# Moving both layer-norm normalizations from ScalarE to VectorE, with bias tensors and their semaphores removed

A Trainium2 kernel in raw Bass, reviewed for correctness before it was run.

## The reference

~~~python
import numpy as np
import jax
import jax.numpy as jnp
def _softmax(x, axis=-1):
    return jax.nn.softmax(x, axis=axis)
def _gelu(x):
    return jax.nn.gelu(x, approximate=True)
def _silu(x):
    return jax.nn.silu(x)
def _sigmoid(x):
    return jax.nn.sigmoid(x)
def _layernorm(x, axis=-1, eps=1e-05):
    m = jnp.mean(x, axis=axis, keepdims=True)
    v = jnp.var(x, axis=axis, keepdims=True)
    return (x - m) / jnp.sqrt(v + eps)
def _scatter_add(tgt, idx, src, axis=0):
    return tgt.at[idx].add(src)
def _segment_sum(src, seg, n):
    return jax.ops.segment_sum(src, seg, n)
kernel_name = 'mk_flamingo_gated_d1_seqx_r8_a9c8e6'
def setup_inputs(seed: int=0):
    np.random.seed(seed)
    _w = jnp.asarray
    def _rec_inputs():
        import jax
        import jax.numpy as jnp
        _rk = jax.random.key(seed)
        x = -0.0003929 + 0.9999 * jax.random.normal(jax.random.fold_in(_rk, 1), (16, 128, 256), jnp.float32)
        _lenS = 128 - jax.random.randint(jax.random.fold_in(_rk, 7), (16,), 0, max(1, 128 // 4) + 1, jnp.int32)
        _lenS2 = 128 - jax.random.randint(jax.random.fold_in(_rk, 8), (16,), 0, max(1, 128 // 4) + 1, jnp.int32)
        _ctx_2048P = jax.random.normal(jax.random.fold_in(_rk, 11), (16, 16, 256), jnp.float32)
        _ctx_2048c = jax.random.dirichlet(jax.random.fold_in(_rk, 511), 0.3 * jnp.ones((16,), jnp.float32), (16, 128))
        _ctx_2048t = jnp.einsum('bsk,bkd->bsd', _ctx_2048c, _ctx_2048P)
        _ctx_2048t = _ctx_2048t * jax.lax.rsqrt(jnp.mean(jnp.square(_ctx_2048t)) + 1e-12) * 0.953939
        ctx_2048 = -0.000514642 + 1.00011 * (_ctx_2048t + 0.3 * jax.random.normal(jax.random.fold_in(_rk, 611), (16, 128, 256), jnp.float32))
        _g = jax.random.normal(jax.random.fold_in(_rk, 9001), (2, 1), jnp.float32)
        _g = jnp.sign(_g) * jnp.maximum(jnp.abs(_g), 1.0) + (_g == 0) * 1.0
        g_xattn = _g[0]
        g_ffn = _g[1]
        return (x, ctx_2048, g_xattn, g_ffn)
    x, ctx_2048, g_xattn, g_ffn = _rec_inputs()
    def _L0_xattn_setup():
        import jax, jax.numpy as jnp
        import numpy as np
        DIM = 256
        NHEADS = 32
        HEAD_DIM = DIM // NHEADS
        EPS = 1e-06
        def _rmsnorm(t):
            return t * jax.lax.rsqrt(jnp.mean(t * t, axis=-1, keepdims=True) + EPS)
        key = jax.random.key(seed)
        kx, kc, kq, kk, kv = jax.random.split(key, 5)
        x = jax.random.normal(kx, (2, 512, DIM), dtype=jnp.float32)
        context = jax.random.normal(kc, (2, 64, DIM), dtype=jnp.float32)
        std = 0.02
        Wq = jax.random.normal(kq, (DIM, DIM), dtype=jnp.float32) * std
        Wk = jax.random.normal(kk, (DIM, DIM), dtype=jnp.float32) * std
        Wv = jax.random.normal(kv, (DIM, DIM), dtype=jnp.float32) * std
        return {'x': x, 'context': context, 'Wq': Wq, 'Wk': Wk, 'Wv': Wv}
    _L0_xattn_all = _L0_xattn_setup()
    _L0_xattn_in = {k: v for k, v in _L0_xattn_all.items() if k in ('Wq', 'Wk', 'Wv')}
    del _L0_xattn_all
    def _L0_ffn_setup():
        import jax, jax.numpy as jnp
        import numpy as np
        DIM = 256
        HID = 704
        ZERO_POINT = 128.0
        def _qlinear(x, wq, scale):
            W = (wq.astype(jnp.float32) - ZERO_POINT) * scale[:, None]
            return jnp.einsum('bsd,hd->bsh', x, W)
        key = jax.random.key(seed)
        ks = jax.random.split(key, 7)
        B, S = (4, 256)
        sg = jax.random.uniform(ks[1], (HID,)) * (0.02 / np.sqrt(DIM)) + 0.0001
        su = jax.random.uniform(ks[3], (HID,)) * (0.02 / np.sqrt(DIM)) + 0.0001
        sd = jax.random.uniform(ks[5], (DIM,)) * (0.02 / np.sqrt(HID)) + 0.0001
        return {'x': jax.random.normal(ks[0], (B, S, DIM), dtype=jnp.float32), 'wq_gate': jax.random.randint(ks[2], (HID, DIM), 0, 32, dtype=jnp.int32), 's_gate': sg, 'wq_up': jax.random.randint(ks[4], (HID, DIM), 0, 32, dtype=jnp.int32), 's_up': su, 'wq_down': jax.random.randint(ks[6], (DIM, HID), 0, 32, dtype=jnp.int32), 's_down': sd}
    _L0_ffn_all = _L0_ffn_setup()
    _L0_ffn_in = {k: v for k, v in _L0_ffn_all.items() if k in ('wq_gate', 's_gate', 'wq_up', 's_up', 'wq_down', 's_down')}
    del _L0_ffn_all
    return {'x': x, 'ctx_2048': ctx_2048, 'g_xattn': g_xattn, 'g_ffn': g_ffn, 'L0_xattn_Wq': _L0_xattn_in['Wq'], 'L0_xattn_Wk': _L0_xattn_in['Wk'], 'L0_xattn_Wv': _L0_xattn_in['Wv'], 'L0_ffn_wq_gate': _L0_ffn_in['wq_gate'], 'L0_ffn_s_gate': _L0_ffn_in['s_gate'], 'L0_ffn_wq_up': _L0_ffn_in['wq_up'], 'L0_ffn_s_up': _L0_ffn_in['s_up'], 'L0_ffn_wq_down': _L0_ffn_in['wq_down'], 'L0_ffn_s_down': _L0_ffn_in['s_down']}
def reference(x, ctx_2048, g_xattn, g_ffn, L0_xattn_Wq, L0_xattn_Wk, L0_xattn_Wv, L0_ffn_wq_gate, L0_ffn_s_gate, L0_ffn_wq_up, L0_ffn_s_up, L0_ffn_wq_down, L0_ffn_s_down):
    import jax
    import jax.numpy as jnp
    def _L0_xattn_ref(x, context, Wq, Wk, Wv):
        import jax, jax.numpy as jnp
        import numpy as np
        DIM = 256
        NHEADS = 32
        HEAD_DIM = DIM // NHEADS
        EPS = 1e-06
        def _rmsnorm(t):
            return t * jax.lax.rsqrt(jnp.mean(t * t, axis=-1, keepdims=True) + EPS)
        b, n, _ = x.shape
        m = context.shape[1]
        q = x @ Wq.T
        k_raw = context @ Wk.T
        v_raw = context @ Wv.T
        q = q.reshape(b, n, NHEADS, HEAD_DIM).transpose(0, 2, 1, 3)
        kv = jnp.concatenate([k_raw, v_raw], axis=-1)
        kv = kv.reshape(b, m, NHEADS, HEAD_DIM, 2)
        k = kv[..., 0].transpose(0, 2, 1, 3)
        v = kv[..., 1].transpose(0, 2, 1, 3)
        q = _rmsnorm(q)
        k = _rmsnorm(k)
        scale = HEAD_DIM ** (-0.5)
        scores = jnp.einsum('bhnd,bhmd->bhnm', q, k) * scale
        attn = jax.nn.softmax(scores, axis=-1)
        out = jnp.einsum('bhnm,bhmd->bhnd', attn, v)
        return out.transpose(0, 2, 1, 3).reshape(b, n, NHEADS * HEAD_DIM)
    def _L0_ffn_ref(x, wq_gate, s_gate, wq_up, s_up, wq_down, s_down):
        import jax, jax.numpy as jnp
        import numpy as np
        DIM = 256
        HID = 704
        ZERO_POINT = 128.0
        def _qlinear(x, wq, scale):
            W = (wq.astype(jnp.float32) - ZERO_POINT) * scale[:, None]
            return jnp.einsum('bsd,hd->bsh', x, W)
        gate = _qlinear(x, wq_gate, s_gate)
        gate = jax.nn.silu(gate)
        up = _qlinear(x, wq_up, s_up)
        return _qlinear(gate * up, wq_down, s_down)
    x = x + jnp.tanh(g_xattn[0]) * _L0_xattn_ref(_layernorm(x, axis=-1), ctx_2048, L0_xattn_Wq, L0_xattn_Wk, L0_xattn_Wv)
    x = x + jnp.tanh(g_ffn[0]) * _L0_ffn_ref(_layernorm(x, axis=-1), L0_ffn_wq_gate, L0_ffn_s_gate, L0_ffn_wq_up, L0_ffn_s_up, L0_ffn_wq_down, L0_ffn_s_down)
    return x
_drawn_inputs = setup_inputs
def setup_inputs(seed=0):
    import zlib
    import numpy as np
    out = dict(_drawn_inputs(seed))
    spreads = {}
    factors = {'L0_ffn_s_gate': 8.0, 'L0_ffn_s_up': 8.0, 'L0_ffn_s_down': 8.0}
    for name, (base, spread) in spreads.items():
        noise = np.random.default_rng([zlib.crc32(name.encode()), seed]).standard_normal(out[name].shape)
        drawn = base * np.exp(spread * noise) if base else spread * noise
        out[name] = jnp.asarray(drawn.astype(out[name].dtype))
    for name, factor in factors.items():
        out[name] = (out[name] * factor).astype(out[name].dtype)
    return out
~~~

## The kernel before

This version passed the check below.

Parts that the change does not touch are left out, as marked.

~~~python
from contextlib import ExitStack
import concourse.bass as bass
from concourse import mybir
ALU = mybir.AluOpType
ACT = mybir.ActivationFunctionType
AX = mybir.AxisListType
F32 = mybir.dt.float32
F32R = mybir.dt.float32r
F16 = mybir.dt.float16
I32 = mybir.dt.int32
P = 128
HD = 8
LN_EPS = 1e-5
RMS_EPS = 1e-6
ZERO_POINT = 128.0
MID_SCALE = 0.375 ** 0.2
NEWTON_EXCESS = 0.001
START_SCALE = (0.5 * MID_SCALE / (1 - NEWTON_EXCESS)) ** (1 / 3)
START_BITS = 1593900416.0
ROOT_STEPS = 7
UNIT = 64.0
F32R_INTEGERS = 4096.0
BLOCK = 32
SLOTW = HD + 1
HEADS_PER_OCTET = 8
def build_program(nc, x, ctx, g_xattn, g_ffn, Wq, Wk, Wv, wq_gate, s_gate, wq_up, s_up, wq_down, s_down, out):
    B, S, D = x.shape
    HID = wq_gate.shape[0]
    H = D // HD
    KC = D // P
    NJ = -(-HID // P)
    LAST = HID - (NJ - 1) * P
    PAIRS = B // 2
    OCTETS = H // HEADS_PER_OCTET
    GROUPS = H // 4
    TOK = 2 * S
# ... lines 37 to 43 left out
    TASKS = ["turn0", "out0", "v0", "stackq0", "stackk0", "qk0", "ffn2", "ffn3", "ffn4", "ffn5", "turn1",
             "out1", "v1", "stackq1", "stackk1", "qk1", "turn2", "y0", "y1", "ffn0", "ffn1"]
    PREP = {"ffn2": 0, "ffn3": 1, "ffn4": 2, "ffn5": 3, "turn2": 4, "y0": 5, "y1": 6, "ffn0": 7, "ffn1": 8}
    NBANK = 3
# ... lines 48 to 57 left out
    FIRST, FIRST_STEADY, LAST_STEADY = -1, 2, PAIRS - 3
    def use(p, task):
        pos = TASKS.index(task)
        q = p if isinstance(p, int) else FIRST_STEADY
        n = sum(exists(i, t) for i in range(FIRST, q + 1) for k, t in enumerate(TASKS)
                if k % NBANK == pos % NBANK and (i < q or k <= pos))
        return pos % NBANK, n if isinstance(p, int) else n + len(TASKS) // NBANK * (p - FIRST_STEADY)
    BATCHES = ((0, 1), (1, 4), (4, B))
    def since(v, least):
        return v >= least if isinstance(v, int) else True
    with ExitStack() as stack:
        def sb(name, shape, dt=F32):
            return stack.enter_context(nc.sbuf_tensor(name, shape, dt))
        def sem(name):
            return stack.enter_context(nc.semaphore(name))
# ... lines 73 to 89 left out
        wide = sb("wide", [1, 1], I32)
        scales = sb("scales", [P, 3, NJ])
        half_gate = sb("half_gate", [P, NJ])
        down_scale = sb("down_scale", [P, D])
        gates = sb("gates", [P, 2])
        tanh_gates = sb("tanh_gates", [P, 2])
        ident = sb("ident", [P, P])
        ident16 = sb("ident16", [P, P], F16)
        x_stats = sb("x_stats", [P, B, 6])
        x_mean_var = sb("x_mean_var", [P, B, 2])
        x1_stats = sb("x1_stats", [P, 6])
        x1_mean_var = sb("x1_mean_var", [P, 2])
        x_bias = sb("x_bias", [P, B])
        x1_bias = sb("x1_bias", [P, 1])
        xn = sb("xn", [P, 2, D])
        x1n = sb("x1n", [P, 2, D])
        x_root = [sb(f"x_root_{part}", [P, B]) for part in ("in", "y", "xy", "v", "p")]
        root = [sb(f"root_{part}", [P, 2 * H + 1]) for part in ("in", "y", "xy", "v", "p")]
        root_in, root_y = root[0:2]
        xc_hi = sb("xc_hi", [P, 2, 2 * KC, P], F32R)
        xc_lo = sb("xc_lo", [P, 2, 2 * KC, P], F32R)
        squares = sb("squares", [P, 2 * D])
        qk_raw = sb("qk_raw", [P, 2 * H, HD])
        sums = sb("sums", [P, 2 * H])
        qk_unit = sb("qk_unit", [P, 2 * H, HD])
        qk_parts = sb("qk_parts", [P, 2 * H, 4, HD], F16)
# ... lines 116 to 131 left out
        score_ps = [stack.enter_context(nc.psum_tensor(f"score_ps{i}", [P, HEADS_PER_OCTET, P], F32)) for i in range(2)]
        pv_ps = stack.enter_context(nc.psum_tensor("pv_ps", [P, 512], F32))
        bank = [stack.enter_context(nc.psum_tensor(f"bank{i}", [P, 512], F32)) for i in range(NBANK)]
# ... lines 135 to 153 left out
        w_max_row_loaded = sem("w_max_row_loaded")
        w_turned = sem("w_turned")
        w_hi_ready = sem("w_hi_ready")
        w_lo_ready = sem("w_lo_ready")
        prep_hi = sem("prep_hi")
        filled = [sem(f"filled{i}") for i in range(NBANK)]
        drained = [sem(f"drained{i}") for i in range(NBANK)]
        ctx_turned = sem("ctx_turned")
        x_stats_ready = sem("x_stats_ready")
        x_mean_ready = sem("x_mean_ready")
        x_eps_added = sem("x_eps_added")
        x_root_steps = sem("x_root_steps")
        x_bias_ready = sem("x_bias_ready")
        x1_bias_ready = sem("x1_bias_ready")
        xn_ready = sem("xn_ready")
        stats2_ready = sem("stats2_ready")
        mean2_ready = sem("mean2_ready")
        x1n_ready = sem("x1n_ready")
        eps_added = sem("eps_added")
        root_in_ready = sem("root_in_ready")
        root_steps = sem("root_steps")
        xc_hi_ready = sem("xc_hi_ready")
        squares_ready = sem("squares_ready")
        sums_ready = sem("sums_ready")
        unit_ready = sem("unit_ready")
        qk_hi_ready = sem("qk_hi_ready")
# ... lines 180 to 194 left out
        result_ready = sem("result_ready")
        def tile_of(b):
            if isinstance(b, int):
                return x_all[:, b, :]
            return x_all[:, bass.ds(b, 1), :].rearrange("p a d -> p (a d)")
        def dram_tile(t, b):
            if isinstance(b, int):
                return t[b]
            return t[bass.ds(b, 1)].rearrange("a s d -> (a s) d")
        def w_transposed(m):
            return score_ps[m % 2][:, 0:4, :] if m < 2 else score_ps[0][:, 4:8, :]
        def head_view(n, part):
            per, first, count = ((3, 0, 8), (2, 24, 4))[part]
            return bass.AP(v_blocks, (n * H + first) * BLOCK,
                           [[2 * H * BLOCK, P], [per * BLOCK, count], [BLOCK + SLOTW, per], [1, HD]])
        def first_keys(quadrant):
# ... lines 211 to 230 left out
        def _(sp):
# ... lines 232 to 252 left out
            def iteration(p):
                for e in range(2):
# ... lines 255 to 270 left out
                    if e == 1 and (not isinstance(p, int) or p >= 2):
                        for k in range(2):
                            done = 2 * (p - 2) + k
                            sp.wait_ge(result_ready, done + 3)
                            sp.dma_start(dram_tile(out, done), tile_of(done)).then_inc(stored, 16)
            run(sp, iteration)
            sp.wait_ge(stored, 16 * B)
        @block.gpsimd
        def _(pool):
# ... lines 280 to 299 left out
            def split_qk(p, e):
# ... lines 301 to 304 left out
                nc.gpsimd.tensor_tensor(qk_parts[:, :, 1, :], qk_unit[:], qk_parts[:, :, 0, :],
                                        ALU.subtract).then_inc(qk_lo_ready, 1)
            def split_hidden(p, q, j):
                n = NJ * (p - q) + j
                pool.wait_ge(h_hi_ready, n + 1)
                r = rows(j)
                nc.gpsimd.tensor_tensor(h_lo[0:r, j, :], hidden[0:r, j % 3, :], h_hi[0:r, j, :].bitcast(F32),
                                        ALU.subtract).then_inc(h_lo_ready, 1)
            def add_attention(p, e):
                b = 2 * p + e - 1
                if has_tile(p, b):
                    k, n = use(p, f"out{e}")
                    pool.wait_ge(drained[k], n)
                    nc.gpsimd.tensor_tensor(tile_of(b), tile_of(b), attn[:], ALU.add).then_inc(x1_ready, 1)
            def add_y(p, e):
                if isinstance(p, int) and p == PAIRS + 1:
# ... lines 321 to 323 left out
                pool.wait_ge(drained[k], n)
                nc.gpsimd.tensor_tensor(y_sb[:, e, :], y_sb[:, e, :], down_scale[:], ALU.mult).then_inc(y_scaled, 1)
                pool.wait_ge(y_scaled, done + 1)
                nc.gpsimd.tensor_tensor(tile_of(done), tile_of(done), y_sb[:, e, :], ALU.add).then_inc(result_ready, 1)
            def qk_norm(p, e):
                b = 2 * p + e
                if not has_tile(p, b + 2):
                    return
                pool.wait_ge(root_steps, (ROOT_STEPS + 1) * (b + 3))
                k, m = use(p, f"qk{e}")
                pool.wait_ge(drained[k], m)
                if since(b, -1):
                    pool.wait_ge(qk_lo_ready, b + 2)
                nc.gpsimd.tensor_tensor(qk_unit[:], qk_raw[:], root_y[:, 0:2 * H].unsqueeze(2).to_broadcast([P, 2 * H, HD]),
                                        ALU.mult).then_inc(unit_ready, 1)
            def real(p, task):
                return here(p, task) and not (isinstance(p, int) and p == 0)
# ... lines 341 to 359 left out
        def _(act):
# ... lines 361 to 372 left out
            def convert_down():
                nc.scalar.activation(dn_raw[:], dn_int[:], ACT.Identity, bias=minus_zero_point[:]).then_inc(w_converted, 1)
            def exp_octet(p, e, t):
                b = 2 * p + e
# ... lines 377 to 382 left out
                nc.scalar.activation(probs[:, t % 2, :], score_ps[t % 2][:].rearrange("p h n -> p (h n)"),
                                     ACT.Exp, scale=float(HD) ** 0.5 / UNIT ** 2).then_inc(probs_ready, 1)
            def drain_pv(p, e):
                b = 2 * p + e
# ... lines 387 to 389 left out
            def drain_v(p, e):
# ... lines 391 to 401 left out
                src = bank[k][:, 24 * HD:D].rearrange("p (t i d) -> p t i d", i=2, d=HD)
                nc.scalar.activation(head_view(n, 1), src, ACT.Identity, scale=tanh_gates[:, 0:1]).then_inc(drained[k], 1)
            def turn_hi(p, e):
                b = 2 * p + e
# ... lines 406 to 425 left out
            def square(p, e):
                b = 2 * p + e
                if has_tile(p, b + 2):
                    k, m = use(p, f"qk{e}")
                    act.wait_ge(filled[k], m)
                    if since(b, -1):
                        act.wait_ge(sums_ready, b + 2)
                    nc.scalar.activation(squares[:], bank[k][:], ACT.Square).then_inc(squares_ready, 1)
            def copy_qk(p, e):
                b = 2 * p + e
                if has_tile(p, b + 2):
                    k, m = use(p, f"qk{e}")
                    act.wait_ge(filled[k], m)
                    if since(b, -1):
                        act.wait_ge(unit_ready, b + 2)
                    nc.scalar.copy(qk_raw[:].rearrange("p h d -> p (h d)"), bank[k][:]).then_inc(drained[k], 1)
            def normalize(p, e):
                b = 2 * p + e + 3
                if not has_tile(p, b):
                    return
                if isinstance(b, int):
                    batch = 1 + [b < last for first, last in BATCHES].index(True)
                    act.wait_ge(x_bias_ready, batch)
                    one = slice(b, b + 1)
                else:
                    one = bass.ds(b, 1)
                if since(b, 2):
                    k, m = use(p, "turn0") if e else use(p - 1, "turn1")
                    act.wait_ge(filled[k], m)
                nc.scalar.activation(xn[:, 1 - e, :], tile_of(b), ACT.Identity, bias=x_bias[:, one],
                                     scale=x_root[1][:, one]).then_inc(xn_ready, 1)
            def normalize2(p, e):
                b = 2 * p + e - 1
                if not has_tile(p, b):
                    return
                act.wait_ge(x1_bias_ready, b + 1)
                if since(b, 2):
                    k, m = use(p if e else p - 1, "turn2")
                    act.wait_ge(filled[k], m)
                nc.scalar.activation(x1n[:, 1 - e, :], tile_of(b), ACT.Identity, bias=x1_bias[:], scale=root_y[:, 2 * H:]).then_inc(x1n_ready, 1)
            def drain_y(p, e):
                task = f"y{e}"
                if not here(p, task):
                    return
                k, m = use(p, task)
                if isinstance(p, int) and p == 0:
                    prep(task, k, m)
                    return
                if isinstance(p, int) and p == PAIRS + 1:
                    return
                done = 2 * (p - 2) + e
                act.wait_ge(filled[k], m)
                act.wait_ge(result_ready, done + 1)
                nc.scalar.copy(y_sb[:, e, :], bank[k][:, 0:D]).then_inc(drained[k], 1)
            def tanh_chunk(p, q, j):
# ... lines 481 to 489 left out
                if isinstance(n, int) and n == 0:
                    act.wait_ge(scale_steps, 2)
                if since(n, 2):
                    act.wait_ge(silu2_ready, n - 1)
                r = rows(j)
                nc.scalar.activation(tanh_g[0:r, j % 2, :], bank[k][0:r, 0:TOK], ACT.Tanh,
                                     scale=half_gate[0:r, j:j + 1]).then_inc(tanh_g_ready, 1)
            def upper(p, q, j):
                task = f"ffn{j}"
# ... lines 499 to 516 left out
            def turn2_hi(p):
                if not here(p, "turn2"):
                    return
                k, m = use(p, "turn2")
                if isinstance(p, int) and p == 0:
                    prep("turn2", k, m)
                    return
                act.wait_ge(filled[k], m)
                nc.scalar.copy(x2_hi[:].rearrange("p c n -> p (c n)"), bank[k][:]).then_inc(x2_hi_ready, 1)
            def begin(p):
                first = isinstance(p, int) and p == FIRST
                drain_pv(p, 0)
                exp_octet(p, 0, 0)
                turn_hi(p, 0)
                if first:
                    upper_weight(2)
                    act.wait_ge(small_loaded, 16 * 7)
                    nc.scalar.activation(tanh_gates[:], gates[:], ACT.Tanh).then_inc(tanh_ready, 1)
                exp_octet(p, 0, 1)
                drain_v(p, 0)
                if not first:
                    normalize(p, 0)
                upper(p - 1, 1, 0)
                if isinstance(p, int) and p == PAIRS + 1:
                    tanh_chunk(p, 2, 2)
                upper(p - 1, 1, 1)
                stack_keys(p, 0)
            def iteration(p):
                first = isinstance(p, int) and p == FIRST
                square(p, 0)
                exp_octet(p, 0, 2)
                copy_qk(p, 0)
                if first:
                    normalize(p, 0)
                if not (isinstance(p, int) and p == PAIRS + 1):
                    tanh_chunk(p, 2, 2)
                tanh_chunk(p, 2, 3)
                exp_octet(p, 0, 3)
                upper(p, 2, 2)
                if isinstance(p, int) and p == PAIRS - 1:
                    normalize2(p, 0)
                tanh_chunk(p, 2, 4)
                if ending(p):
                    upper(p, 2, 3)
                drain_pv(p, 1)
                exp_octet(p, 1, 0)
                tanh_chunk(p, 2, 5)
                if isinstance(p, int) and p == PAIRS:
                    normalize2(p, 0)
                turn_hi(p, 1)
                exp_octet(p, 1, 1)
                if not ending(p):
                    upper(p, 2, 3)
                    normalize2(p, 0)
                upper(p, 2, 4)
                drain_v(p, 1)
                upper(p, 2, 5)
                if first:
                    convert_gate_up()
                    square(p, 1)
                    copy_qk(p, 1)
                    convert_down()
                    mask_first_keys()
                    normalize(p, 1)
                else:
                    stack_keys(p, 1)
                    normalize(p, 1)
                    square(p, 1)
                    copy_qk(p, 1)
                exp_octet(p, 1, 2)
                turn2_hi(p)
                drain_y(p, 0)
                exp_octet(p, 1, 3)
                if not (isinstance(p, int) and p == 0):
                    normalize2(p, 1)
                drain_y(p, 1)
                tanh_chunk(p, 1, 0)
                tanh_chunk(p, 1, 1)
                if isinstance(p, int) and p == 0:
                    normalize2(p, 1)
                begin(p + 1)
            upper_weight(0)
            normalize(-2, 1)
            upper_weight(1)
            begin(FIRST)
            run(act, iteration)
        @block.vector
        def _(dve):
            nc.vector.memset(root_in[:], 1.0)
            nc.vector.memset(weight_max[:], 0.0)
            nc.vector.memset(minus_zero_point[:], -ZERO_POINT).then_inc(minus_ready, 1)
            def root_chain(buffers, cols, count, before, first=1, last=ROOT_STEPS):
                r_in, y, xy, v, q = (b[:, cols] for b in buffers)
                stt = nc.vector.scalar_tensor_tensor
                steps = (
                    lambda: stt(out=xy, in0=r_in, scalar=-1.0, in1=y, op0=ALU.mult, op1=ALU.mult),
                    lambda: stt(out=v, in0=xy, scalar=1.0, in1=y, op0=ALU.mult, op1=ALU.mult),
                    lambda: stt(out=y, in0=v, scalar=3 * START_SCALE ** 2, in1=y, op0=ALU.add, op1=ALU.mult),
                    lambda: stt(out=xy, in0=r_in, scalar=1.0, in1=y, op0=ALU.mult, op1=ALU.mult),
                    lambda: stt(out=v, in0=xy, scalar=1.0, in1=y, op0=ALU.mult, op1=ALU.mult),
                    lambda: stt(out=q, in0=v, scalar=-10 / 3 * MID_SCALE ** 2, in1=v, op0=ALU.add, op1=ALU.mult),
                    lambda: stt(out=y, in0=q, scalar=5 * MID_SCALE ** 4, in1=y, op0=ALU.add, op1=ALU.mult),
                )
                for n in range(first, last + 1):
# ... lines 621 to 626 left out
            def x_means(i):
                first, last = BATCHES[i]
                dve.wait_ge(x_stats_ready, last)
                for b in range(first, last):
                    nc.vector.bn_aggr(x_mean_var[:, b, :], x_stats[:, b, :]).then_inc(x_mean_ready, 1)
                dve.wait_ge(x_mean_ready, last)
                nc.vector.tensor_scalar(x_root[0][:, first:last], x_mean_var[:, first:last, 1], LN_EPS, None,
                                        ALU.add).then_inc(x_eps_added, 1)
                dve.wait_ge(x_eps_added, i + 1)
                nc.vector.tensor_scalar(x_root[1][:, first:last].bitcast(I32), x_root[0][:, first:last].bitcast(I32), -0.5,
                                        START_BITS, ALU.mult, ALU.add).then_inc(x_root_steps, 1)
            def x_roots(i, first=1, last=ROOT_STEPS):
                root_chain(x_root, slice(*BATCHES[i]), x_root_steps, (ROOT_STEPS + 1) * i, first, last)
            def x_offsets(i):
                first, last = BATCHES[i]
                dve.wait_ge(x_root_steps, (ROOT_STEPS + 1) * (i + 1))
                nc.vector.scalar_tensor_tensor(out=x_bias[:, first:last], in0=x_mean_var[:, first:last, 0], scalar=-1.0,
                                               in1=x_root[1][:, first:last], op0=ALU.mult, op1=ALU.mult).then_inc(x_bias_ready, 1)
            def lower_weight(m):
                dve.wait_ge(w_hi_ready, m + 1)
                nc.vector.tensor_tensor(w_lo[:, :, m * D:(m + 1) * D], w_transposed(m).rearrange("p (k a) n -> p k (a n)", k=KC),
                                        w_hi[:, :, m * D:(m + 1) * D].bitcast(F32), ALU.subtract).then_inc(w_lo_ready, 1)
            x_statistics(0, 0, 1)
            x_means(0)
            x_roots(0)
            x_offsets(0)
            lower_weight(0)
            lower_weight(1)
            def wait_for_root_buffers(p, b):
                if has_tile(p, b - 1):
                    dve.wait_ge(stats2_ready, b)
                if since(b, -1) and has_tile(p, b + 1):
                    dve.wait_ge(unit_ready, b + 2)
                if since(b, 2):
                    dve.wait_ge(x1n_ready, b - 1)
            def root_inputs(p, e):
                b = 2 * p + e
                if not has_roots(p, b):
# ... lines 665 to 667 left out
                if has_tile(p, b - 1):
                    nc.vector.bn_aggr(x1_mean_var[:], x1_stats[:]).then_inc(mean2_ready, 1)
                    dve.wait_ge(mean2_ready, b)
                    nc.vector.tensor_scalar(root_in[:, 2 * H:], x1_mean_var[:, 1:2], LN_EPS, None, ALU.add).then_inc(root_in_ready, 1)
                if has_tile(p, b + 2):
                    dve.wait_ge(sums_ready, b + 3)
                    nc.vector.tensor_scalar(root_in[:, 0:2 * H], sums[:], HD * RMS_EPS, UNIT ** -2, ALU.add, ALU.mult).then_inc(eps_added, 1)
                if has_tile(p, b - 1):
                    dve.wait_ge(root_in_ready, b)
                if has_tile(p, b + 2):
                    dve.wait_ge(eps_added, b + 3)
                nc.vector.tensor_scalar(root_y[:].bitcast(I32), root_in[:].bitcast(I32), -0.5, START_BITS, ALU.mult,
                                        ALU.add).then_inc(root_steps, 1)
            def x1_offset(p, e):
                b = 2 * p + e
                if has_tile(p, b - 1):
                    dve.wait_ge(root_steps, (ROOT_STEPS + 1) * (b + 3))
                    nc.vector.scalar_tensor_tensor(out=x1_bias[:], in0=x1_mean_var[:, 0:1], scalar=-1.0, in1=root_y[:, 2 * H:],
                                                   op0=ALU.mult, op1=ALU.mult).then_inc(x1_bias_ready, 1)
            def roots(p, e, first, last):
                b = 2 * p + e
                if has_roots(p, b):
                    root_chain(root, slice(0, 2 * H + 1), root_steps, (ROOT_STEPS + 1) * (b + 2), first, last)
            def turn_lo(p, e):
                b = 2 * p + e
                if has_tile(p, b + 2):
                    k, m = use(p, f"turn{e}")
                    dve.wait_ge(filled[k], m)
                    dve.wait_ge(xc_hi_ready, b + 3)
                    nc.vector.tensor_tensor(xc_lo[:, e, :, :].rearrange("p a n -> p (a n)"), bank[k][:],
                                            xc_hi[:, e, :, :].rearrange("p a n -> p (a n)").bitcast(F32),
                                            ALU.subtract).then_inc(drained[k], 1)
            def sum_squares(p, e):
                b = 2 * p + e
# ... lines 702 to 706 left out
            def qk_upper(p, e):
# ... lines 708 to 710 left out
                dve.wait_ge(unit_ready, b + 3)
                if since(b, -1):
                    k, m = use(p, f"stackk{e}")
                    dve.wait_ge(filled[k], m)
                nc.vector.tensor_copy(qk_parts[:, :, 0, :], qk_unit[:]).then_inc(qk_hi_ready, 1)
            def qk_double(p, e):
# ... lines 717 to 721 left out
                W = HD // 2
# ... lines 723 to 762 left out
            def statistics2(p, e):
                b = 2 * p + e - 1
                if has_tile(p, b):
                    dve.wait_ge(x1_ready, b + 1)
                    nc.vector.bn_stats(x1_stats[:], tile_of(b)).then_inc(stats2_ready, 1)
            def gate(p, q, j):
                task = f"ffn{j}"
# ... lines 770 to 780 left out
                nc.vector.scalar_tensor_tensor(out=silu2[0:r, j % 2, :], in0=tanh_g[0:r, j % 2, :], scalar=1.0,
                                               in1=bank[k][0:r, 0:TOK], op0=ALU.add, op1=ALU.mult).then_inc(silu2_ready, 1)
            def up(p, q, j):
                task = f"ffn{j}"
# ... lines 785 to 790 left out
                if since(n, 3):
                    dve.wait_ge(h_lo_ready, n - 1 if j == 2 and not isinstance(p, int) else n - 2)
                nc.vector.scalar_tensor_tensor(out=hidden[0:r, j % 3, :], in0=silu2[0:r, j % 2, :], scalar=scales[0:r, 2, j:j + 1],
                                               in1=bank[k][0:r, TOK:2 * TOK], op0=ALU.mult, op1=ALU.mult).then_inc(drained[k], 1)
            def prep(task, k, m):
                part = PREP[task]
                dve.wait_ge(filled[k], m)
                dve.wait_ge(prep_hi, part + 1)
                if part < NJ:
                    r = rows(part)
                    nc.vector.tensor_tensor(gu_lo[:, part, :, :, 0:r],
                                            bank[k][:].rearrange("p (a c n) -> p a c n", a=2, c=KC)[:, :, :, 0:r],
                                            gu_hi[:, part, :, :, 0:r].bitcast(F32), ALU.subtract).then_inc(drained[k], 1)
                    return
                for a in range(2):
# ... lines 806 to 809 left out
            def turn2_lo(p):
# ... lines 811 to 818 left out
                nc.vector.tensor_tensor(x2_lo[:].rearrange("p c n -> p (c n)"), bank[k][:],
                                        x2_hi[:].rearrange("p c n -> p (c n)").bitcast(F32),
                                        ALU.subtract).then_inc(drained[k], 1)
            def prep_y(p, e):
                if isinstance(p, int) and p == 0:
                    prep(f"y{e}", *use(p, f"y{e}"))
            def add_last_pair():
                for e in range(2):
                    k, n = use(PAIRS + 1, f"y{e}")
                    dve.wait_ge(filled[k], n)
                    nc.vector.tensor_tensor(y_sb[:, e, :], bank[k][:, 0:D], down_scale[:], ALU.mult).then_inc(last_y_scaled, 1)
                for e in range(2):
                    done = B - 2 + e
                    dve.wait_ge(last_y_scaled, e + 1)
                    nc.vector.tensor_tensor(tile_of(done), tile_of(done), y_sb[:, e, :], ALU.add).then_inc(result_ready, 1)
            def scale_setup():
                dve.wait_ge(small_loaded, 16 * 7)
                for r, j0, j1 in ((P, 0, NJ - 1), (LAST, NJ - 1, NJ)):
                    nc.vector.tensor_scalar(half_gate[0:r, j0:j1], scales[0:r, 0, j0:j1], 0.5, None, ALU.mult).then_inc(scale_steps, 1)
                dve.wait_ge(scale_steps, 2)
                for r, j0, j1 in ((P, 0, NJ - 1), (LAST, NJ - 1, NJ)):
                    nc.vector.tensor_tensor(scales[0:r, 2, j0:j1], half_gate[0:r, j0:j1], scales[0:r, 1, j0:j1],
                                            ALU.mult).then_inc(scale_steps, 1)
                dve.wait_ge(tanh_ready, 1)
                nc.vector.tensor_scalar(down_scale[:], down_scale[:], tanh_gates[:, 1:2], None, ALU.mult).then_inc(scale_steps, 1)
            def widest_weight(part):
                dve.wait_ge(w_converted, 1)
                if part < 2:
                    nc.vector.tensor_reduce(weight_max[:, part:part + 1], gu_raw[:, part, 0:NJ - 1, :], AX.XY, ALU.max,
                                            apply_absolute_value=True).then_inc(w_max_steps, 1)
                    nc.vector.tensor_reduce(weight_max[0:LAST, 3 + part:4 + part], gu_raw[0:LAST, part, NJ - 1, :], AX.X, ALU.max,
                                            apply_absolute_value=True).then_inc(w_max_steps, 1)
                    return
                nc.vector.tensor_reduce(weight_max[:, 2:3], dn_raw[:], AX.XY, ALU.max, apply_absolute_value=True).then_inc(w_max_steps, 1)
                dve.wait_ge(w_max_steps, 5)
                nc.vector.tensor_reduce(weight_max[:, 5:6], weight_max[:, 0:5], AX.X, ALU.max).then_inc(w_max_steps, 1)
# ... lines 855 to 857 left out
                dve.wait_ge(w_max_steps, 7)
                nc.vector.tensor_scalar(wide[:], wide_max[:], F32R_INTEGERS, None, ALU.is_gt).then_inc(w_max_steps, 1)
            def begin(p):
                first = isinstance(p, int) and p == FIRST
                second = isinstance(p, int) and p == FIRST + 1
                out_reciprocal(p, 0)
                turn_lo(p, 0)
                if first:
                    lower_weight(2)
                    x_statistics(1, 1, 4)
                    x_means(1)
                    x_roots(1)
                    x_offsets(1)
                out_divide(p, 0)
                if second:
                    x_statistics(2, 10, B)
                stack_queries(p, 0)
                if second:
                    x_means(2)
                    widest_weight(0)
                if isinstance(p, int) and p == PAIRS:
                    gate(p, 2, 2)
                statistics2(p, 0)
            def iteration(p):
                first = isinstance(p, int) and p == FIRST
                second = isinstance(p, int) and p == FIRST + 1
                early = isinstance(p, int) and p == 0
                sum_squares(p, 0)
                root_inputs(p, 0)
                if isinstance(p, int) and p == PAIRS:
                    up(p, 2, 2)
                    roots(p, 0, 1, 2)
                    gate(p, 2, 3)
                    roots(p, 0, 3, 3)
                    up(p, 2, 3)
                    roots(p, 0, 4, 7)
                    x1_offset(p, 0)
                    gate(p, 2, 4)
                    up(p, 2, 4)
                elif second:
                    for n in range(1, ROOT_STEPS + 1):
                        roots(p, 0, n, n)
                        x_roots(2, n, n)
                    x_offsets(2)
                    gate(p, 2, 2)
                    gate(p, 2, 3)
                else:
                    roots(p, 0, 1, 5)
                    gate(p, 2, 2)
                    roots(p, 0, 6, 6)
                    up(p, 2, 2)
                    roots(p, 0, 7, 7)
                    gate(p, 2, 3)
                    x1_offset(p, 0)
                    up(p, 2, 3)
                if first:
                    turn_lo(p, 1)
                qk_upper(p, 0)
                if not (isinstance(p, int) and p == PAIRS):
                    gate(p, 2, 4)
                    up(p, 2, 4)
                gate(p, 2, 5)
                up(p, 2, 5)
                if not first:
                    turn_lo(p, 1)
                qk_double(p, 1)
                out_reciprocal(p, 1)
                out_divide(p, 1)
                if first:
# ... lines 927 to 932 left out
                    roots(p, 1, 3, 4)
                else:
                    stack_queries(p, 1)
                    if second:
                        widest_weight(1)
                        widest_weight(2)
                    statistics2(p, 1)
                    sum_squares(p, 1)
                    root_inputs(p, 1)
                    roots(p, 1, 1, 1 if early else 4)
                turn2_lo(p)
                prep_y(p, 0)
                if early:
                    roots(p, 1, 2, 4)
                if second:
                    any_wide_weight()
                roots(p, 1, 5, 7)
                x1_offset(p, 1)
                if first:
                    x_statistics(2, 4, 7)
                if second:
                    prep_y(p, 1)
                qk_upper(p, 1)
                if first:
                    x_statistics(2, 7, 10)
                gate(p, 1, 0)
                qk_double(p, 2)
                up(p, 1, 0)
                gate(p, 1, 1)
                up(p, 1, 1)
# ... lines 963 to 968 left out
        def _(pe):
# ... lines 970 to 976 left out
            def claim(p, task):
                k, m = use(p, task)
                if since(m, 2):
                    pe.wait_ge(drained[k], m - 1)
                return k
            def scores(p, e, t):
# ... lines 983 to 986 left out
                if t == 0:
                    k, m = use(p, "stackq0") if e else use(p - 1, "stackq1")
                    pe.wait_ge(drained[k], m)
                    if isinstance(b, int) and b == 0:
# ... lines 991 to 1029 left out
            def turn(p, e):
# ... lines 1031 to 1037 left out
                last.then_inc(ctx_turned, 1)
                pe.wait_ge(xn_ready, b + 3)
                for c in range(KC):
                    last = nc.tensor.transpose(bank[k][:, c * P:(c + 1) * P], xn[:, e, c * P:(c + 1) * P], ident[:])
# ... lines 1042 to 1094 left out
            def prep(task):
# ... lines 1096 to 1110 left out
                last.then_inc(filled[k], 1)
            def turn2(p):
                if not here(p, "turn2"):
                    return
                if isinstance(p, int) and p == 0:
                    return prep("turn2")
                k = claim(p, "turn2")
                pe.wait_ge(x1n_ready, 2 * p)
                for c in range(KC):
                    for e in range(2):
# ... lines 1121 to 1229 left out
INPUTS = ["x", "ctx_2048", "g_xattn", "g_ffn", "L0_xattn_Wq", "L0_xattn_Wk", "L0_xattn_Wv", "L0_ffn_wq_gate",
          "L0_ffn_s_gate", "L0_ffn_wq_up", "L0_ffn_s_up", "L0_ffn_wq_down", "L0_ffn_s_down"]
def kernel(**inputs):
# ... lines 1233 to 1237 left out
    for name in INPUTS:
        a = np.ascontiguousarray(inputs[name])
        arrays[f"{name}_dram"] = a
        args.append(nc.dram_tensor(f"{name}_dram", a.shape, mybir.dt.from_np(a.dtype), kind="ExternalInput").ap())
    x = arrays["x_dram"]
    args.append(nc.dram_tensor("out_dram", x.shape, mybir.dt.from_np(x.dtype), kind="ExternalOutput").ap())
# ... lines 1244 to 1247 left out
~~~

## The change

Both layer norms used to run on ScalarE as an Identity activation, with a bias of minus mean times inverse root prepared on VectorE. The change applies mean and root directly on VectorE in one `tensor_scalar` with subtract and multiply. That removes `x_bias`, `x1_bias`, two semaphores and the small VectorE instructions that formed the biases. It also frees ScalarE for the exponentials and PSUM drains.

~~~diff
--- before.py
+++ after.py
@@ -98,10 +98,8 @@
         x_stats = sb("x_stats", [P, B, 6])
         x_mean_var = sb("x_mean_var", [P, B, 2])
         x1_stats = sb("x1_stats", [P, 6])
         x1_mean_var = sb("x1_mean_var", [P, 2])
-        x_bias = sb("x_bias", [P, B])
-        x1_bias = sb("x1_bias", [P, 1])
         xn = sb("xn", [P, 2, D])
         x1n = sb("x1n", [P, 2, D])
         x_root = [sb(f"x_root_{part}", [P, B]) for part in ("in", "y", "xy", "v", "p")]
         root = [sb(f"root_{part}", [P, 2 * H + 1]) for part in ("in", "y", "xy", "v", "p")]
@@ -162,10 +160,8 @@
         x_stats_ready = sem("x_stats_ready")
         x_mean_ready = sem("x_mean_ready")
         x_eps_added = sem("x_eps_added")
         x_root_steps = sem("x_root_steps")
-        x_bias_ready = sem("x_bias_ready")
-        x1_bias_ready = sem("x1_bias_ready")
         xn_ready = sem("xn_ready")
         stats2_ready = sem("stats2_ready")
         mean2_ready = sem("mean2_ready")
         x1n_ready = sem("x1n_ready")
@@ -438,32 +434,8 @@
                     act.wait_ge(filled[k], m)
                     if since(b, -1):
                         act.wait_ge(unit_ready, b + 2)
                     nc.scalar.copy(qk_raw[:].rearrange("p h d -> p (h d)"), bank[k][:]).then_inc(drained[k], 1)
-            def normalize(p, e):
-                b = 2 * p + e + 3
-                if not has_tile(p, b):
-                    return
-                if isinstance(b, int):
-                    batch = 1 + [b < last for first, last in BATCHES].index(True)
-                    act.wait_ge(x_bias_ready, batch)
-                    one = slice(b, b + 1)
-                else:
-                    one = bass.ds(b, 1)
-                if since(b, 2):
-                    k, m = use(p, "turn0") if e else use(p - 1, "turn1")
-                    act.wait_ge(filled[k], m)
-                nc.scalar.activation(xn[:, 1 - e, :], tile_of(b), ACT.Identity, bias=x_bias[:, one],
-                                     scale=x_root[1][:, one]).then_inc(xn_ready, 1)
-            def normalize2(p, e):
-                b = 2 * p + e - 1
-                if not has_tile(p, b):
-                    return
-                act.wait_ge(x1_bias_ready, b + 1)
-                if since(b, 2):
-                    k, m = use(p if e else p - 1, "turn2")
-                    act.wait_ge(filled[k], m)
-                nc.scalar.activation(x1n[:, 1 - e, :], tile_of(b), ACT.Identity, bias=x1_bias[:], scale=root_y[:, 2 * H:]).then_inc(x1n_ready, 1)
             def drain_y(p, e):
                 task = f"y{e}"
                 if not here(p, task):
                     return
@@ -533,10 +505,8 @@
                     act.wait_ge(small_loaded, 16 * 7)
                     nc.scalar.activation(tanh_gates[:], gates[:], ACT.Tanh).then_inc(tanh_ready, 1)
                 exp_octet(p, 0, 1)
                 drain_v(p, 0)
-                if not first:
-                    normalize(p, 0)
                 upper(p - 1, 1, 0)
                 if isinstance(p, int) and p == PAIRS + 1:
                     tanh_chunk(p, 2, 2)
                 upper(p - 1, 1, 1)
@@ -545,30 +515,23 @@
                 first = isinstance(p, int) and p == FIRST
                 square(p, 0)
                 exp_octet(p, 0, 2)
                 copy_qk(p, 0)
-                if first:
-                    normalize(p, 0)
                 if not (isinstance(p, int) and p == PAIRS + 1):
                     tanh_chunk(p, 2, 2)
                 tanh_chunk(p, 2, 3)
                 exp_octet(p, 0, 3)
                 upper(p, 2, 2)
-                if isinstance(p, int) and p == PAIRS - 1:
-                    normalize2(p, 0)
                 tanh_chunk(p, 2, 4)
                 if ending(p):
                     upper(p, 2, 3)
                 drain_pv(p, 1)
                 exp_octet(p, 1, 0)
                 tanh_chunk(p, 2, 5)
-                if isinstance(p, int) and p == PAIRS:
-                    normalize2(p, 0)
                 turn_hi(p, 1)
                 exp_octet(p, 1, 1)
                 if not ending(p):
                     upper(p, 2, 3)
-                    normalize2(p, 0)
                 upper(p, 2, 4)
                 drain_v(p, 1)
                 upper(p, 2, 5)
                 if first:
@@ -576,28 +539,21 @@
                     square(p, 1)
                     copy_qk(p, 1)
                     convert_down()
                     mask_first_keys()
-                    normalize(p, 1)
                 else:
                     stack_keys(p, 1)
-                    normalize(p, 1)
                     square(p, 1)
                     copy_qk(p, 1)
                 exp_octet(p, 1, 2)
                 turn2_hi(p)
                 drain_y(p, 0)
                 exp_octet(p, 1, 3)
-                if not (isinstance(p, int) and p == 0):
-                    normalize2(p, 1)
                 drain_y(p, 1)
                 tanh_chunk(p, 1, 0)
                 tanh_chunk(p, 1, 1)
-                if isinstance(p, int) and p == 0:
-                    normalize2(p, 1)
                 begin(p + 1)
             upper_weight(0)
-            normalize(-2, 1)
             upper_weight(1)
             begin(FIRST)
             run(act, iteration)
         @block.vector
@@ -636,21 +592,31 @@
                 nc.vector.tensor_scalar(x_root[1][:, first:last].bitcast(I32), x_root[0][:, first:last].bitcast(I32), -0.5,
                                         START_BITS, ALU.mult, ALU.add).then_inc(x_root_steps, 1)
             def x_roots(i, first=1, last=ROOT_STEPS):
                 root_chain(x_root, slice(*BATCHES[i]), x_root_steps, (ROOT_STEPS + 1) * i, first, last)
-            def x_offsets(i):
-                first, last = BATCHES[i]
-                dve.wait_ge(x_root_steps, (ROOT_STEPS + 1) * (i + 1))
-                nc.vector.scalar_tensor_tensor(out=x_bias[:, first:last], in0=x_mean_var[:, first:last, 0], scalar=-1.0,
-                                               in1=x_root[1][:, first:last], op0=ALU.mult, op1=ALU.mult).then_inc(x_bias_ready, 1)
+            def normalize(p, e):
+                b = 2 * p + e + 3
+                if not has_tile(p, b):
+                    return
+                if isinstance(b, int):
+                    batch = 1 + [b < last for first, last in BATCHES].index(True)
+                    dve.wait_ge(x_root_steps, (ROOT_STEPS + 1) * batch)
+                    one = slice(b, b + 1)
+                else:
+                    one = bass.ds(b, 1)
+                if since(b, 2):
+                    k, m = use(p, "turn0") if e else use(p - 1, "turn1")
+                    dve.wait_ge(filled[k], m)
+                nc.vector.tensor_scalar(xn[:, 1 - e, :], tile_of(b), x_mean_var[:, one, 0], x_root[1][:, one],
+                                        ALU.subtract, ALU.mult).then_inc(xn_ready, 1)
             def lower_weight(m):
                 dve.wait_ge(w_hi_ready, m + 1)
                 nc.vector.tensor_tensor(w_lo[:, :, m * D:(m + 1) * D], w_transposed(m).rearrange("p (k a) n -> p k (a n)", k=KC),
                                         w_hi[:, :, m * D:(m + 1) * D].bitcast(F32), ALU.subtract).then_inc(w_lo_ready, 1)
             x_statistics(0, 0, 1)
             x_means(0)
             x_roots(0)
-            x_offsets(0)
+            normalize(-2, 1)
             lower_weight(0)
             lower_weight(1)
             def wait_for_root_buffers(p, b):
                 if has_tile(p, b - 1):
@@ -677,14 +643,18 @@
                 if has_tile(p, b + 2):
                     dve.wait_ge(eps_added, b + 3)
                 nc.vector.tensor_scalar(root_y[:].bitcast(I32), root_in[:].bitcast(I32), -0.5, START_BITS, ALU.mult,
                                         ALU.add).then_inc(root_steps, 1)
-            def x1_offset(p, e):
-                b = 2 * p + e
-                if has_tile(p, b - 1):
-                    dve.wait_ge(root_steps, (ROOT_STEPS + 1) * (b + 3))
-                    nc.vector.scalar_tensor_tensor(out=x1_bias[:], in0=x1_mean_var[:, 0:1], scalar=-1.0, in1=root_y[:, 2 * H:],
-                                                   op0=ALU.mult, op1=ALU.mult).then_inc(x1_bias_ready, 1)
+            def normalize2(p, e):
+                b = 2 * p + e - 1
+                if not has_tile(p, b):
+                    return
+                dve.wait_ge(root_steps, (ROOT_STEPS + 1) * (b + 3))
+                if since(b, 2):
+                    k, m = use(p if e else p - 1, "turn2")
+                    dve.wait_ge(filled[k], m)
+                nc.vector.tensor_scalar(x1n[:, 1 - e, :], tile_of(b), x1_mean_var[:, 0:1], root_y[:, 2 * H:],
+                                        ALU.subtract, ALU.mult).then_inc(x1n_ready, 1)
             def roots(p, e, first, last):
                 b = 2 * p + e
                 if has_roots(p, b):
                     root_chain(root, slice(0, 2 * H + 1), root_steps, (ROOT_STEPS + 1) * (b + 2), first, last)
@@ -866,9 +836,8 @@
                     lower_weight(2)
                     x_statistics(1, 1, 4)
                     x_means(1)
                     x_roots(1)
-                    x_offsets(1)
                 out_divide(p, 0)
                 if second:
                     x_statistics(2, 10, B)
                 stack_queries(p, 0)
@@ -877,8 +846,9 @@
                     widest_weight(0)
                 if isinstance(p, int) and p == PAIRS:
                     gate(p, 2, 2)
                 statistics2(p, 0)
+                normalize(p, 0)
             def iteration(p):
                 first = isinstance(p, int) and p == FIRST
                 second = isinstance(p, int) and p == FIRST + 1
                 early = isinstance(p, int) and p == 0
@@ -890,16 +860,15 @@
                     gate(p, 2, 3)
                     roots(p, 0, 3, 3)
                     up(p, 2, 3)
                     roots(p, 0, 4, 7)
-                    x1_offset(p, 0)
+                    normalize2(p, 0)
                     gate(p, 2, 4)
                     up(p, 2, 4)
                 elif second:
                     for n in range(1, ROOT_STEPS + 1):
                         roots(p, 0, n, n)
                         x_roots(2, n, n)
-                    x_offsets(2)
                     gate(p, 2, 2)
                     gate(p, 2, 3)
                 else:
                     roots(p, 0, 1, 5)
@@ -907,9 +876,9 @@
                     roots(p, 0, 6, 6)
                     up(p, 2, 2)
                     roots(p, 0, 7, 7)
                     gate(p, 2, 3)
-                    x1_offset(p, 0)
+                    normalize2(p, 0)
                     up(p, 2, 3)
                 if first:
                     turn_lo(p, 1)
                 qk_upper(p, 0)
@@ -946,9 +915,10 @@
                     roots(p, 1, 2, 4)
                 if second:
                     any_wide_weight()
                 roots(p, 1, 5, 7)
-                x1_offset(p, 1)
+                normalize2(p, 1)
+                normalize(p, 1)
                 if first:
                     x_statistics(2, 4, 7)
                 if second:
                     prep_y(p, 1)
~~~

## The check

The check is the build for the chip, then a run in the instruction-level simulator with its race detector on. The run must end, and the outputs must be finite and agree with the reference within bounds. The ways it can end:

A. it passes
B. a data race: two accesses to the same memory (SBUF, PSUM or DRAM) that nothing orders, a PSUM bank conflict among them
C. a semaphore race: a wait that different increments can meet, or an increment or clear that is not ordered with a wait and can change what the wait sees
D. deadlock or hang: instructions wait on each other for ever, whether the build finds the cycle, the simulator stops, or the run times out
E. NaN or inf turns up in an output or on the way
F. wrong values: finite, but they differ from the reference by more than the check allows
G. a read of memory that was never written or still holds another tile's data, or an access out of bounds
H. the build refuses the kernel: no space, an operand or instruction that the hardware rules do not allow, or a check of the builder such as low-precision accumulation
I. the chip stops the program with an error

## The review, before the run

**Least trusted place: the wait in `normalize2`.** The scalar operand `root_y[:, 2 * H:]` comes from `root_chain`, on the same engine. The deleted `x1_offset` set `b = 2 * p + e` and waited for `(ROOT_STEPS + 1) * (b + 3)`. The new `normalize2` sets `b = 2 * p + e - 1` but keeps `dve.wait_ge(root_steps, (ROOT_STEPS + 1) * (b + 3))`. The threshold is now 8·(2p+e+2), which is 8 lower.

Counts: `roots` passes `(ROOT_STEPS + 1) * (b + 2)` with b = 2p+e as the count before the chain. The first guess in `root_inputs` adds one and the seven steps add seven, so the root is final at 8·(2p+e+3). `qk_norm` on GpSimd waits for exactly that value.

First use is p=0, e=1 (tile 0). The chain starts at 24, the guess makes 25 and step 7 makes 32. `normalize2` waits for 24, which was met before this chain began.

In `iteration`, `roots(p, 1, 5, 7)` is followed directly by `normalize2(p, 1)`. Step 7 writes `y` over `slice(0, 2 * H + 1)`, including column 2H. The next instruction reads that column with no wait on the write. For e=0 only `gate(p, 2, 3)` lies between, and its waits do not concern step 7. In the `PAIRS` branch nothing lies between.

The remaining wait, `filled[k]` for `turn2`, concerns PE reading `x1n` and says nothing about step 7.

Program order on VectorE does not close this. The Trainium skill's "VectorE: DVE Perf Modes" says the pipeline drain does not make a same-engine read after write safe, and that a `[P,1]` scalar operand is read stale. The kernel waits on its own semaphores elsewhere for this reason: `mean2_ready`, `scale_steps`, `w_max_steps`, `last_y_scaled`. A race detector should report the `root_y` write against the read.

**Checked and found safe**
- `normalize`, static tiles: thresholds of 8, 16 and 24 for batches 1, 2 and 3 match eight increments per batch. Its `b` is the tile number and `batch` is derived from it.
- `normalize`, loop tiles: there is no root wait, but tile 4 at p=0, e=1 has already waited for 24 on VectorE. `x_means` waits for the means.
- `xn` reuse: `normalize(p, 0)` waits for `turn1` of p-1 and `normalize(p, 1)` for `turn0` of p. Each matches the half it overwrites.
- `xn_ready`: `turn` waits for `b + 3`, that is 1, 2, 3, 4. The writes for tiles 0, 1, 2, 3 come in that order.
- `x1n` reuse: `normalize2(p, 1)` follows `turn2_lo(p)` and also waits for the `turn2` fill. `turn2` waits for `x1n_ready` at 2p, the count after tile 2p-1.
- `x1_mean_var`: the read follows the `mean2_ready` wait in `root_inputs`. The next overwrite waits for `x1n_ready` at `b - 1`.
- `root_y` overwrite: the next first guess is held by the same `x1n_ready` wait, so write after read is closed.
- Deadlock: the fills that `normalize` needs were already awaited by the corresponding `turn_lo`. `normalize(-2, 1)` needs only batch 0's root. `normalize(-1, 0)` precedes `turn_lo(-1, 1)`.
- Tile coverage: `normalize2` is called for e=0 in the general and `PAIRS` branches. At p=0, e=0 there is no tile, so omitting it from `second` is harmless.
- Operands: both pointer scalars are `[P, 1]` float32, and `tensor_scalar` is already used with a pointer scalar.
- Numerics: (x − mean)·root is the same function as before.
- Removed names: no shown line still uses `x_bias`, `x1_bias` or their semaphores.

If the simulator simply ran VectorE in order and the detector accepted that, the values would be right. The kernel's consistent same-engine waits argue against this.

Chances: A 8%, B 85%, C 2%, D 2%, E 0.5%, F 1%, G 0.5%, H 1%, I 0%.

Forecast: B.

## The result

The version failed with a data race.

~~~text
RaceCondition: Single-core race (core 0)
READ(root_y) without proper synchronization with prior op WRITE(root_y) which is DVE instruction #155, but this READ is only synchronized with DVE instructions through #154.
Prior Instruction I-1368 : DVE TensorScalarPtr wait:S[root_steps]>=31 out=[dt.float32@root_y_set:[[65, 128], [1, 65]]] in=[dt.float32@root_p_set:[[65, 128], [1, 65]], 2.2813662820995213, dt.float32@root_y_set:[[65, 128], [1, 65]]] op0=AluOpType.add reverse0=False op1=AluOpType.mult reverse1=False apply_transpose=False is_tensor_scalar_addr=False is_scalar_tensor_tensor=True is_tensor_tensor_scan=False negate_second_output=False  update:S[root_steps]++1
Current Instruction I-1370 : DVE TensorScalarPtr wait:S[root_steps]>=24 out=[dt.float32@x1n_set:[[512, 128], [1, 256]]] in=[dt.float32@x_all_set:[[4096, 128], [1, 256]], dt.float32@x1_mean_var_set:[[2, 128], [1, 1]], dt.float32@root_y_set+64:[[65, 128], [1, 1]]] op0=AluOpType.subtract reverse0=False op1=AluOpType.mult reverse1=False apply_transpose=False is_tensor_scalar_addr=False is_scalar_tensor_tensor=False is_tensor_tensor_scan=False negate_second_output=False  update:S[x1n_ready]++1
~~~

## The repair

A later version passed the same check. Against the failing version:

~~~diff
--- before.py
+++ after.py
@@ -642,19 +642,19 @@
                     dve.wait_ge(root_in_ready, b)
                 if has_tile(p, b + 2):
                     dve.wait_ge(eps_added, b + 3)
                 nc.vector.tensor_scalar(root_y[:].bitcast(I32), root_in[:].bitcast(I32), -0.5, START_BITS, ALU.mult,
                                         ALU.add).then_inc(root_steps, 1)
             def normalize2(p, e):
                 b = 2 * p + e - 1
                 if not has_tile(p, b):
                     return
-                dve.wait_ge(root_steps, (ROOT_STEPS + 1) * (b + 3))
+                dve.wait_ge(root_steps, (ROOT_STEPS + 1) * (b + 4))
                 if since(b, 2):
                     k, m = use(p if e else p - 1, "turn2")
                     dve.wait_ge(filled[k], m)
                 nc.vector.tensor_scalar(x1n[:, 1 - e, :], tile_of(b), x1_mean_var[:, 0:1], root_y[:, 2 * H:],
                                         ALU.subtract, ALU.mult).then_inc(x1n_ready, 1)
             def roots(p, e, first, last):
                 b = 2 * p + e
                 if has_roots(p, b):
                     root_chain(root, slice(0, 2 * H + 1), root_steps, (ROOT_STEPS + 1) * (b + 2), first, last)
~~~

## Why

**The fault.** The new `normalize2` redefines `b` but keeps the wait written for the old one. The deleted `x1_offset` had `b = 2 * p + e` and waited for `(ROOT_STEPS + 1) * (b + 3)`, which is 8·(2p+e+3). The new function has `b = 2 * p + e - 1` and `dve.wait_ge(root_steps, (ROOT_STEPS + 1) * (b + 3))`, which is 8·(2p+e+2). That is one whole round of eight increments too low.

**The counts.** Each round adds eight to `root_steps`: one for the first guess in `root_inputs` and seven in `root_chain`. `roots` passes `(ROOT_STEPS + 1) * (b + 2)` with b = 2p+e as the count before the round. The round therefore ends at 8·(2p+e+3), the value that `qk_norm` on GpSimd also waits for.

**The reported pair.** The current instruction reads `x_all_set` and writes `x1n_set`, both without an offset. That is tile 0 and half `1 - e` = 0, so e=1 and p=0, where b=0 and the threshold is 24. This matches `wait:S[root_steps]>=24`.

The round for p=0, e=1 starts at 24. The guess makes 25, and the seventh step waits for 31 and makes 32. The prior instruction shows `wait:S[root_steps]>=31`. It has the operands of the chain's last line, `stt(out=y, in0=q, scalar=5 * MID_SCALE ** 4, in1=y, op0=ALU.add, op1=ALU.mult)`, and writes all 65 columns of `root_y`.

`normalize2(p, 1)` follows `roots(p, 1, 5, 7)` and reads `root_y_set+64`, column 2H. A wait for 24 was met before this round began. The reader is thus covered only by the wait for 31 that VectorE had already passed, and that does not include the seventh step. This agrees with "only synchronized with DVE instructions through #154" against a write that is #155.

The old code was ordered. `x1_offset` waited for the finished root, and the ScalarE activation waited on `x1_bias_ready`, which came after it.

**The repair.** The one changed line raises the threshold to `(ROOT_STEPS + 1) * (b + 4)`. With the new `b` this is 8·(2p+e+3), or 32 in the reported case. The wait now needs the increment attached to the seventh step's own instruction. This is a cure: the read cannot begin until the write it needs has completed. The single line serves all call sites, the `PAIRS` branch included. Nothing else changed, so `normalize`, the moved call sites and the removed semaphores were not the cause, and the repaired version passed with them.

**Not settled.** The message reports one race. Whether the e=0 calls would also have been reported was not run, and neither was what values the failing version would have produced. The body of the loop in `root_chain` is left out; its waits are inferred from the `>=31` in the message.

## On a chip

Probably harmful: the Trainium skill's "VectorE: DVE Perf Modes" reports that on trn2 a `[P,1]` operand written by the previous VectorE instruction, with no semaphore between, was read stale in every trial, and that one intervening VectorE instruction removes this. By the code, a stale column would hold the value of the chain's third step, about `MID_SCALE` (0.82) times the true root, so `x1n` would be scaled wrongly wherever `normalize2` directly follows the seventh step. That page measured a `tensor_reduce` producer, and this kernel was not run on a chip.

## The review in hindsight

The forecast was right, and the deciding step was to re-evaluate the copied expression under the new definition: "The threshold is now 8·(2p+e+2), which is 8 lower." The count for p=0, e=1 (24 against 32) is the pair the tool reported.

One flaw concerns the e=0 call. The review says of it "only `gate(p, 2, 3)` lies between, and its waits do not concern step 7". Most of `gate` is left out, so its waits could not be checked in full. The same skill page also says that one intervening VectorE instruction removes the staleness, so as a hazard on the chip that call differs from e=1 where `gate` issues an instruction, but not in the `PAIRS` branch, where nothing lies between. This did not affect the verdict, because e=1 has nothing between.

## What to carry to other kernels

When an instruction moves into a function that defines the same index name differently, recompute every wait threshold with real numbers and compare it with the count its producer leaves behind. A VectorE instruction that reads what an earlier VectorE instruction wrote still needs a wait that cannot be met before that write has completed, or an explicit drain between the two: a threshold that an earlier round already met does not order the read after the new write. Removing an intermediate instruction, such as a bias computation, can also remove the ordering its wait supplied, so check that the replacement waits for the same final count.
